# A change to a kernel

A Trainium2 kernel in raw Bass. Each change is traced through the code before it is run; then its result is given, and at the end why.

## The kernel

This version passes the check below. Parts that the changes do not touch are left out, as marked.

~~~python
from contextlib import ExitStack
import concourse.bass as bass
from concourse import mybir
ALU = mybir.AluOpType
ACT = mybir.ActivationFunctionType
AX = mybir.AxisListType.X
F32 = mybir.dt.float32
F32R = mybir.dt.float32r
BF16 = mybir.dt.bfloat16
I32 = mybir.dt.int32
P = 128
def macaron_kernel(nc, x_in, W_qkv, b_qkv, W_o, b_o, gate_w, w_up, w_down, expert_bias,
                   Wq, Wk, Wv, f_gate, f_up, f_down, out, stages=("moe0", "attn0", "moe1", "ffn0", "attn1", "ffn1")):
    NB, S, D = x_in.shape
    TPB = S // P
    NPAIR = NB // 2
    NE, HID, _ = w_up.shape
    CPE = HID // P
    CH = NE * CPE
    NPR = b_qkv.shape[0] // 3 // P
    DH = P // 2
    HD = NPR * P
    F = f_gate.shape[0]
    FT = -(-F // P)
# ... lines 25 to 31 left out
    with ctx:
        def sb(name, shape, dt=F32):
            return ctx.enter_context(nc.sbuf_tensor(name, shape, dt))
        def psum(name, shape, dt=F32):
# ... lines 36 to 38 left out
        def sems(prefix, names):
            return {n: sem(f"{prefix}_{n}") for n in names.split()}
        bank = [psum(f"bank{i}", [P, 512]) for i in range(8)]
        x = sb("x_res", [P, NB * TPB, D])
        ident = sb("ident", [P, P])
        ident_bf = sb("ident_bf", [P, P], BF16)
        upT_hi = sb("upT_hi", [P, CH, P], F32R)
        upT_lo = sb("upT_lo", [P, CH, P], F32R)
        downT = sb("downT", [P, CH, D])
        gateT_hi = sb("gateT_hi", [P, NE], F32R)
        gateT_lo = sb("gateT_lo", [P, NE], F32R)
        ebias = sb("ebias", [P, NE])
        tri = sb("tri", [P, NE, NE])
        pick = sb("pick", [3 * NE, NE, P], BF16)
# ... lines 53 to 55 left out
        bqk = sb("bqk", [P, NPR, 3])
        bv = sb("bv", [P, HD])
        woT = sb("woT", [P, NPR, D])
        bo = sb("bo", [P, 1])
        fgT = sb("fgT", [P, F])
        fuT = sb("fuT", [P, F])
        fdT = sb("fdT", [P, FT, D])
# ... lines 63 to 72 left out
        stage = carve((2 * CH + 1 + 3 * NPR + NPR) * P).rearrange("p (t d) -> p t d", d=P)
        fstage = carve(3 * FT * P)
        fs_v, fs_e = carve(3 * FT * P), carve(3 * FT * P)
# ... lines 76 to 79 left out
        f_x, f_xv, f_xe = carve(S), carve(S), carve(S)
        f_sg = [carve(F) for _ in range(2)]
        f_h = [carve(F) for _ in range(2)]
        f_v = [carve(F) for _ in range(2)]
        f_e = [carve(F) for _ in range(2)]
        f_q = [carve(FT * P) for _ in range(2)]
        f_xT = [carve(S), sb("f_xT1", [P, S])[:, :]]
        f_qT = [carve(FT * P).rearrange("p (c t) -> p c t", c=FT) for _ in range(2)]
        a_q = [carve(S) for _ in range(2)]
        a_k = [carve(S) for _ in range(2)]
        a_v = [carve(S).rearrange("p (t d) -> p t d", d=D) for _ in range(2)]
        a_p = [carve(S) for _ in range(2)]
        a_pT = [carve(S).rearrange("p (t d) -> p t d", d=D) for _ in range(2)]
        a_y = [carve(S) for _ in range(2)]
        NBK = 3 * FT * P // BLK
        bmax = [sb(f"bmax{i}", [P, NBK]) for i in range(2)]
        bscale = [sb(f"bscale{i}", [P, NBK]) for i in range(2)]
        bnudged = [sb(f"bnudged{i}", [P, NBK]) for i in range(2)]
        binv = [sb(f"binv{i}", [P, NBK]) for i in range(2)]
        xmax = sb("xmax", [P, S // BLK])
        xscale = sb("xscale", [P, S // BLK])
        xnudged = sb("xnudged", [P, S // BLK])
        xinv = sb("xinv", [P, S // BLK])
# ... lines 103 to 106 left out
        q_hi = [sb(f"q_hi{i}", [P, S], F32R) for i in range(2)]
        q_lo = [sb(f"q_lo{i}", [P, S], F32R) for i in range(2)]
        k_hi = [sb(f"k_hi{i}", [P, S], F32R) for i in range(2)]
        k_lo = [sb(f"k_lo{i}", [P, S], F32R) for i in range(2)]
# ... lines 111 to 114 left out
        zT = [sb(f"zT{i}", [P, S]) for i in range(2)]
# ... lines 116 to 120 left out
        yT_hi = [sb(f"yT_hi{i}", [P, S], F32R) for i in range(2)]
        yT_lo = [sb(f"yT_lo{i}", [P, S], F32R) for i in range(2)]
        exp_l = sb("exp_l", [P, TPB, NE])
        den = sb("den", [P, TPB, NE])
        score = sb("score", [P, TPB, NE])
        biased = sb("biased", [P, TPB, NE])
        beats = sb("beats", [P, TPB, NE, NE])
        ties = sb("ties", [P, TPB, NE, NE])
        rank = sb("rank", [P, TPB, NE])
        wsel = sb("wsel", [P, TPB, NE])
        wrest = sb("wrest", [P, TPB, NE])
        w3 = sb("w3", [P, TPB, 3, NE], BF16)
        w3T = [sb(f"w3T{i}", [3 * NE, S], BF16) for i in range(2)]
        wb = [sb(f"wb{i}", [P, S]) for i in range(2)]
# ... lines 135 to 143 stand in the diff
            "moe": "stat dch pch rstd yn yT hi lo logit expl pden srec pool redu rank w3 w3Tp w3T u t h d bc wb acc oT outT",
            "attn0": "dch stat pch rstd yn yT hi lo vp misc pq pk hiq hik loq lok s max exp inv vs z zc o oT outT",
            "ffn": "dch stat pch rstd yn yT xq xT g sg u hc0 hc1 hq hT hTc o acc pad",
            "attn1": "dch stat pch rstd yn yT yc pq qc pk kc pv vc s m max exp inv pt ptc o acc",
        }
        M = {}
        own = {}
        for name in stages:
            kind = name if name in kinds else name[:-1]
            if kind not in own:
                own[kind] = [sems(kind, kinds[kind]), 0]
# ... lines 155 to 179 stand in the diff
            blocks = y.shape[1] // BLK
            yb, vb, eb, qb = (t.rearrange("p (b k) -> p b k", k=BLK) for t in (y, val, exp, q))
            wide = [P, blocks, BLK]
            over = lambda t: t[:, 0:blocks].rearrange("p (b a) -> p b a", a=1).broadcast_to(wide)
            MAGIC = 1.5 * 2.0 ** 22
            return [
                lambda: vec.tensor_reduce(mx[:, 0:blocks], yb, AX, ALU.max, apply_absolute_value=True),
                lambda: vec.tensor_scalar(sc[:, 0:blocks], mx[:, 0:blocks], 1.0 / 6.0, 1e-12, ALU.mult, ALU.max),
                lambda: vec.tensor_scalar(nud[:, 0:blocks], sc[:, 0:blocks], 1.0 + 2.0 ** -21, None, ALU.mult),
                lambda: vec.reciprocal(inv[:, 0:blocks], nud[:, 0:blocks]),
                lambda: pool.tensor_tensor(vb, yb, over(inv), ALU.mult),
                lambda: vec.tensor_scalar(exp.bitcast(I32), val.bitcast(I32), 0x7F800000, None, ALU.bitwise_and),
                lambda: vec.tensor_scalar(exp, exp, 1.0, None, ALU.max),
                lambda: vec.scalar_tensor_tensor(val, exp, MAGIC, val, ALU.mult, ALU.add),
                lambda: vec.scalar_tensor_tensor(val, exp, -MAGIC, val, ALU.mult, ALU.add),
                lambda: pool.tensor_tensor(qb, vb, over(sc), ALU.mult),
# ... lines 196 to 218 stand in the diff
            for w, src in enumerate((Wq, Wk, Wv)):
                sp.dma_start(wqk1[:, w, :], src).then_inc(load["w1"], 16)
        def setup_gpsimd(pool):
            pool.memset(ident[:, :], 0.0).then_inc(setup["id_zero"], 1)
            pool.memset(tri[:, :, :], 1.0).then_inc(setup["id_zero"], 1)
            pool.memset(pick[:, :, :], 0.0).then_inc(setup["id_zero"], 1)
            pool.memset(mask_kq[:, :], 0.0).then_inc(setup["id_zero"], 1)
            pool.memset(mask_qk[:, :], 0.0).then_inc(setup["id_zero"], 1)
            pool.memset(minus_half[:, :], -0.5).then_inc(setup["consts"], 1)
            pool.wait_ge(setup["id_zero"], 5)
            pool.affine_select(out=ident[:, :], in_=ident[:, :], compare_op=ALU.not_equal, fill=1.0,
                               base=0, pattern=[[-1, P]], channel_multiplier=1).then_inc(setup["id"], 1)
            pool.affine_select(out=tri[:, :, :], in_=tri[:, :, :], compare_op=ALU.is_gt, fill=0.0,
                               base=0, pattern=[[1, NE], [-1, NE]], channel_multiplier=0).then_inc(setup["tri"], 1)
            pool.affine_select(out=mask_kq[:, :], in_=mask_kq[:, :], compare_op=ALU.is_ge, fill=NEG,
                               base=0, pattern=[[1, P]], channel_multiplier=-1).then_inc(setup["mask"], 1)
            pool.affine_select(out=mask_qk[:, :], in_=mask_qk[:, :], compare_op=ALU.is_ge, fill=NEG,
                               base=0, pattern=[[-1, P]], channel_multiplier=1).then_inc(setup["mask"], 1)
            for k in range(3):
                if k:
                    pool.wait_ge(setup["pick"], k)
                pool.affine_select(out=pick[:, :, :], in_=pick[:, :, :], compare_op=ALU.not_equal, fill=1.0,
# ... lines 241 to 310 stand in the diff
            for t in range(TPB):
                dve.wait_ge(s["dch"], T.of(links, n, t + 1))
                if t == 0:
                    dve.wait_ge(s["rstd"], T.of(1, n))
# ... lines 315 to 317 left out
        def ln_norm(dve, s, T, n):
            dve.wait_ge(s["rstd"], T.of(1, n + 1))
            dve.wait_ge(s["yT"], T.of(1, n))
            for t in range(TPB):
                nc.vector.tensor_scalar(yn[:, t, :], x[:, T.tile(n, t), :], mv[:, t, 0:1], rstd[:, t:t + 1],
                                        ALU.subtract, ALU.mult).then_inc(s["yn"], 1)
        def ln_rstd(pool, s, T, n, rms=False):
            links = 6 if rms else 1
            k = 0
            def link(ins):
                nonlocal k
                k += 1
                ins.then_inc(s["pch"], 1)
# ... lines 331 to 345 left out
        G = 2 * CH
# ... lines 347 to 359 left out
        def moe_vector(dve, name):
            s, base = M[name]
            LINKS = 8
            def prep_lo(T, n):
                dve.wait_ge(s["hi"], T.at(2, n + 1))
                nc.vector.tensor_tensor(yT_lo[n % 2][:, :], bank[7][:, :], yT_hi[n % 2][:, :].bitcast(F32),
                                        ALU.subtract).then_inc(s["lo"], 1)
            def prep_sigmoid(T, n):
# ... lines 368 to 370 left out
            def prep_rank(T, n):
                dve.wait_ge(s["pool"], T.at(2, n + 1))
                base = n * LINKS + TPB
                bi = biased[:, :, :].rearrange("p t (a e) -> p t a e", a=1).broadcast_to([P, TPB, NE, NE])
                bj = biased[:, :, :].rearrange("p t (e a) -> p t e a", a=1).broadcast_to([P, TPB, NE, NE])
                tr = tri[:, :, :].rearrange("p (a j) i -> p a j i", a=1).broadcast_to([P, TPB, NE, NE])
# ... lines 377 to 379 left out
                nc.vector.tensor_tensor(ties[:, :, :, :], ties[:, :, :, :], tr, ALU.mult).then_inc(s["dch"], 1)
# ... lines 381 to 385 left out
            def chunk(T, g):
                dve.wait_ge(s["u"], T.at(G, g + 1))
                dve.wait_ge(s["wb"], T.at(2 * NE, g // CPE + 1))
                dve.wait_ge(s["h"], T.at(G, max(0, g - 2)))
# ... lines 390 to 397 left out
            def body(T, last):
                for g in range(G):
                    for n, o in ((1, 0), (2, CH)):
# ... lines 401 to 406 left out
                        if g == o + 6:
                            prep_lo(T, n)
                        if g == o + 9:
                            prep_sigmoid(T, n)
# ... lines 411 to 424 stand in the diff
        def moe_gpsimd(pool, name):
            s, base = M[name]
            STEPS = 6
            def prep(T, n):
                k = 0
                def link(ins):
                    nonlocal k
                    k += 1
                    ins.then_inc(s["w3"], 1)
# ... lines 434 to 441 left out
                eb = ebias[:, :].rearrange("p (a e) -> p a e", a=1).broadcast_to([P, TPB, NE])
# ... lines 443 to 450 left out
                link(nc.gpsimd.tensor_tensor(wrest[:, :, :], wsel[:, :, :], w3[:, :, 0, :], ALU.subtract))
                alone(pool)
                link(nc.gpsimd.tensor_copy(w3[:, :, 1, :], wrest[:, :, :]))
                link(nc.gpsimd.tensor_tensor(wsel[:, :, :], wrest[:, :, :], w3[:, :, 1, :], ALU.subtract))
                alone(pool)
                nc.gpsimd.tensor_copy(w3[:, :, 2, :], wsel[:, :, :]).then_inc(s["rank"], 1)
                assert k == STEPS
            def body(T, last):
# ... lines 459 to 465 stand in the diff
            s, base = M[name]
            def prep_hi(T, n):
                act.wait_ge(s["yT"], T.at(2, n + 1))
                act.wait_ge(s["u"], T.at(G, max(0, (n - 1) * CH)))
                nc.scalar.activation(yT_hi[n % 2][:, :], bank[7][:, :], ACT.Copy).then_inc(s["hi"], 1)
            def prep_exp(T, n):
                act.wait_ge(s["logit"], T.at(2, n + 1))
                act.wait_ge(s["pden"], T.at(2, n))
                nc.scalar.activation(exp_l[:, :, :], bank[7][:, 0:TPB * NE], ACT.Exp, scale=-1.0).then_inc(s["expl"], 1)
            def prep_w3T(T, n):
                act.wait_ge(s["w3Tp"], T.at(2, n + 1))
                act.wait_ge(s["bc"], T.at(2 * NE, max(0, (n - 1) * NE)))
                nc.scalar.activation(w3T[n % 2][:, :], bank[7][0:3 * NE, 0:S // 2].bitcast(BF16), ACT.Copy).then_inc(s["w3T"], 1)
            def bcast(T, e):
                act.wait_ge(s["bc"], T.at(2 * NE, e + 1))
                act.wait_ge(s["t"], T.at(G, max(0, CPE * (e - 1))))
                nc.scalar.activation(wb[e % 2][:, :], bank[5][:, :], ACT.Copy).then_inc(s["wb"], 1)
            def square(T, g):
                act.wait_ge(s["t"], T.at(G, g + 1))
                act.wait_ge(s["d"], T.at(G, max(0, g - 2)))
                nc.scalar.activation(hbuf[g % 3][:, :], tbuf[g % 3][:, :], ACT.Square).then_inc(s["h"], 1)
            def evac(T, n):
                act.wait_ge(s["d"], T.at(G, (n + 1) * CH))
                act.wait_ge(s["outT"], T.at(2, n))
                nc.scalar.activation(oT[:, :], bank[3 + n][:, :], ACT.Copy, scale=0.5).then_inc(s["oT"], 1)
            def body(T, last):
                bcast(T, 0)
                for g in range(G):
                    for n, o in ((1, 0), (2, CH)):
                        if n == 2 and last:
                            continue
                        if g == o + 5:
                            prep_hi(T, n)
                        if g == o + 8:
                            prep_exp(T, n)
                        if g == o + 13:
                            prep_w3T(T, n)
                    if g % CPE == CPE - 1 and g + 1 < G:
                        bcast(T, (g + 1) // CPE)
# ... lines 505 to 513 stand in the diff
            s, base = M[name]
            def prep_transpose(T, n):
                pe.wait_ge(s["yn"], T.at(2 * TPB, (n + 1) * TPB))
                pe.wait_ge(s["w3T"], T.at(2, n))
                for t in range(TPB):
                    last = nc.tensor.transpose(bank[7][:, t * P:(t + 1) * P], yn[:, t, :], ident[:, :])
                last.then_inc(s["yT"], 1)
            def prep_logits(T, n):
                pe.wait_ge(s["lo"], T.at(2, n + 1))
                for t in range(TPB):
                    o = bank[7][:, t * NE:(t + 1) * NE]
                    ts = slice(t * P, (t + 1) * P)
                    nc.tensor.matmul(o, yT_hi[n % 2][:, ts], gateT_hi[:, :], start=True, stop=False)
                    nc.tensor.matmul(o, yT_hi[n % 2][:, ts], gateT_lo[:, :], start=False, stop=False)
                    last = nc.tensor.matmul(o, yT_lo[n % 2][:, ts], gateT_hi[:, :], start=False, stop=True)
                last.then_inc(s["logit"], 1)
            def prep_w3(T, n):
                pe.wait_ge(s["rank"], T.at(2, n + 1))
                pe.wait_ge(s["expl"], T.at(2, n + 1))
                dst = bank[7][0:3 * NE, 0:S // 2].bitcast(BF16)
                for t in range(TPB):
                    last = nc.tensor.transpose(dst[:, t * P:(t + 1) * P], w3[:, t, :, :].rearrange("p a e -> p (a e)"),
                                               ident_bf[:, :])
                last.then_inc(s["w3Tp"], 1)
            def bcast(T, e):
                if e % NE == 0:
                    pe.wait_ge(s["w3T"], T.at(2, e // NE + 1))
                pe.wait_ge(s["wb"], T.at(2 * NE, e))
                nc.tensor.matmul(bank[5][:, :], pick[:, e % NE, :], w3T[e // NE % 2][:, :], start=True, stop=True)\
                    .then_inc(s["bc"], 1)
            def up(T, g):
                n, c = g // CH, g % CH
                if c == 0:
                    pe.wait_ge(s["lo"], T.at(2, n + 1))
                pe.wait_ge(s["t"], T.at(G, max(0, g - 2)))
                o = bank[g % 3][:, :]
                nc.tensor.matmul(o, upT_hi[:, c, :], yT_hi[n][:, :], start=True, stop=False)
                nc.tensor.matmul(o, upT_hi[:, c, :], yT_lo[n][:, :], start=False, stop=False)
                nc.tensor.matmul(o, upT_lo[:, c, :], yT_hi[n][:, :], start=False, stop=True).then_inc(s["u"], 1)
            def down(T, g):
                n, c = g // CH, g % CH
                pe.wait_ge(s["h"], T.at(G, g + 1))
                if c == 0:
                    pe.wait_ge(s["oT"], T.at(2, 0))
                nc.tensor.matmul(bank[3 + n][:, :], downT[:, c, :], hbuf[g % 3][:, :], start=c == 0, stop=c == CH - 1)\
                    .then_inc(s["d"], 1)
            def out_transpose(T, n):
                pe.wait_ge(s["oT"], T.at(2, n + 1))
                pe.wait_ge(s["acc"], T.at(2, n))
                for t in range(TPB):
                    last = nc.tensor.transpose(bank[6][:, t * P:(t + 1) * P], oT[:, t * P:(t + 1) * P], ident[:, :])
                last.then_inc(s["outT"], 1)
            def body(T, last):
                bcast(T, 0)
                for g in range(G):
                    for n, o in ((1, 0), (2, CH)):
                        if n == 2 and last:
                            continue
                        if g == o + 4:
                            prep_transpose(T, n)
                        if g == o + 7:
                            prep_logits(T, n)
                        if g == o + 12:
                            prep_w3(T, n)
                    up(T, g)
                    if g % CPE == CPE - 1 and g + 1 < G:
                        bcast(T, (g + 1) // CPE)
                    if g >= 2:
# ... lines 582 to 593 stand in the diff
            body(Turn(0, batches, base), True, False)
            with eng.Fori(1, n - 1) as i:
                body(Turn(i, batches, base), False, False)
            body(Turn(n - 1, batches, base), False, True)
        def active(jj, count, first, last):
            return (jj >= 0 or not first) and jj < count
        def before(k, first):
            return max(0, k) if first else k
        G0 = 2 * NPR
# ... lines 603 to 606 left out
        def attn0_tensor(pe):
            s = M["attn0"]
            def transposes(T, n, use):
                pe.wait_ge(s["yn"], T.of(TPB, n + 1))
                pe.wait_ge(s["misc"], use)
                for t in range(TPB):
                    last = nc.tensor.transpose(bank[7][:, t * P:(t + 1) * P], yn[:, t, :], ident[:, :])
                last.then_inc(s["yT"], 1)
            def v_group(T, n, j, use):
                t, half = j % TPB, j // TPB
                if j == 0:
                    pe.wait_ge(s["lo"], T.of(1, n + 1))
                pe.wait_ge(s["misc"], use)
                ts, hs = slice(t * P, (t + 1) * P), slice(half * S, (half + 1) * S)
# ... lines 621 to 624 left out
            def project(T, g, c):
                n, p = g // NPR, g % NPR
                if p == 0 and c == 0:
                    pe.wait_ge(s["lo"], T.of(1, n + 1))
                pe.wait_ge(s["lok" if c else "loq"], T.at(G0, g))
                ws = slice(p * P, (p + 1) * P)
# ... lines 631 to 635 left out
            def scores(T, g, m, first):
# ... lines 637 to 642 left out
                rows, ks, qs = slice(h * DH, (h + 1) * DH), slice(kt * P, (kt + 1) * P), slice(kt * P, S)
                o = bank[c % 3][:, 0:S - kt * P]
                kh, kl, qh, ql = (t[g % 2][rows, u] for t, u in ((k_hi, ks), (k_lo, ks), (q_hi, qs), (q_lo, qs)))
# ... lines 646 to 649 left out
            def attend(T, g, kt):
# ... lines 651 to 654 left out
                for h in range(2):
                    last = nc.tensor.matmul(bank[5][h * DH:(h + 1) * DH, kt * P:S], vscaled[g % 2][:, 2 * kt + h, :],
# ... lines 657 to 659 left out
            def output(T, g):
                p = g % NPR
                pe.wait_ge(s["zc"], T.at(G0, g + 1))
                if p == 0:
                    pe.wait_ge(s["oT"], T.at(2, g // NPR))
                nc.tensor.matmul(bank[6][:, :], woT[:, p, :], zT[g % 2][:, :], start=p == 0, stop=p == NPR - 1)\
                    .then_inc(s["o"], 1)
            def out_transpose(T, n, use, split):
                pe.wait_ge(s["oT"], T.at(2, n + 1))
                pe.wait_ge(s["misc"], use)
                pe.wait_ge(s["lo"], T.at(2, split))
                for t in range(TPB):
                    last = nc.tensor.transpose(bank[7][:, t * P:(t + 1) * P], oT[:, t * P:(t + 1) * P], ident[:, :])
                last.then_inc(s["outT"], 1)
            def body(T, first, last_turn):
# ... lines 675 to 679 left out
                for g in range(G0):
                    for m in range(T0):
# ... lines 682 to 686 left out
                        if m == 1 and g == NPR + 1 and not last_turn:
                            transposes(T, 2, misc(0))
                        if m == 1 and g == NPR + 2:
# ... lines 690 to 698 left out
                        if m in (3, 6) and NPR + 3 <= g < NPR + 3 + VG // 2 and not last_turn:
                            v_group(T, 2, 2 * (g - NPR - 3) + m // 6, misc())
                        if m >= T0 - TPB and (g >= 1 or not first):
                            attend(T, g - 1, m - (T0 - TPB))
                if last_turn:
                    output(T, G0 - 2)
                    for kt in range(TPB):
                        attend(T, G0 - 1, kt)
                    output(T, G0 - 1)
# ... lines 708 to 713 stand in the diff
            project(Turn(0), 0, 0)
            project(Turn(0), 0, 1)
            steps(pe, 2, body)
        def attn0_vector(dve):
            s = M["attn0"]
            def split_y(T, n):
                dve.wait_ge(s["hi"], T.of(1, n + 1))
                nc.vector.tensor_tensor(yT_lo[n % 2][:, :], bank[7][:, :], yT_hi[n % 2][:, :].bitcast(F32), ALU.subtract)\
                    .then_inc(s["lo"], 1)
            def v_bias(T, n, j):
                t, half = j % TPB, j // TPB
                dve.wait_ge(s["vp"], T.of(VG, n, j + 1))
                if j == 0:
                    dve.wait_ge(s["vs"], T.at(G0, max(0, (n - 1) * NPR)))
                nc.vector.tensor_tensor(v[n % 2][:, t, half * S:(half + 1) * S], bank[7][:, :],
                                        bv[:, half * S:(half + 1) * S], ALU.add).then_inc(s["misc"], 1)
            def split(T, g, c):
                dve.wait_ge(s["hik" if c else "hiq"], T.at(G0, g + 1))
                hi, lo = (k_hi, k_lo) if c else (q_hi, q_lo)
                nc.vector.scalar_tensor_tensor(lo[g % 2][:, :], bank[3 + c][:, :], bqk[:, g % NPR, c:c + 1],
                                               hi[g % 2][:, :].bitcast(F32), ALU.add, ALU.subtract)\
                    .then_inc(s["lok" if c else "loq"], 1)
            def tile_max(T, g, m):
                c = T0 * g + m
                dve.wait_ge(s["s"], T.at(T0 * G0, c + 1))
                nc.vector.tensor_reduce(nmax[g % 2][:, m:m + 1], bank[c % 3][:, 0:S - m // 2 * P], AX, ALU.max, negate=True)\
# ... lines 740 to 748 left out
            def body(T, first, last_turn):
                for g in range(G0):
                    for m in range(T0):
                        tile_max(T, g, m)
                        if m == 1:
# ... lines 754 to 757 left out
                            if g == NPR and not last_turn:
# ... lines 759 to 761 left out
                        if m == 5 and g == NPR and not last_turn:
# ... lines 763 to 765 left out
                        if m == 3 and g == NPR + 1 and not last_turn:
                            split_y(T, 2)
                        if m == 3 and g == NPR + 2:
# ... lines 769 to 771 left out
                        if m == 3 and (g + 1 < G0 or not last_turn):
                            split(T, g + 1, 0)
                        if m == 5 and (g + 1 < G0 or not last_turn):
                            split(T, g + 1, 1)
                        if m in (4, 7) and 3 <= g < 3 + VG // 2:
                            v_bias(T, 1, 2 * (g - 3) + m // 7)
                        if m in (4, 7) and NPR + 3 <= g < NPR + 3 + VG // 2 and not last_turn:
                            v_bias(T, 2, 2 * (g - NPR - 3) + m // 7)
                if last_turn:
                    inverse(T, G0 - 1)
                    add_out(T, 1)
# ... lines 783 to 788 stand in the diff
            split(Turn(0), 0, 0)
            split(Turn(0), 0, 1)
            steps(dve, 2, body)
            dve.wait_ge(s["misc"], NB * (1 + VG))
            nc.vector.engine_nop().then_inc(done["attn0"], 1)
        def attn0_scalar(act):
            s = M["attn0"]
            def round_y(T, n):
                act.wait_ge(s["yT"], T.of(1, n + 1))
                act.wait_ge(s["pk"], T.at(G0, max(0, (n - 1) * NPR)))
                nc.scalar.activation(yT_hi[n % 2][:, :], bank[7][:, :], ACT.Copy).then_inc(s["hi"], 1)
            def rounded(T, g, c):
                act.wait_ge(s["pk" if c else "pq"], T.at(G0, g + 1))
                hi = k_hi if c else q_hi
                nc.scalar.activation(hi[g % 2][:, :], bank[3 + c][:, :], ACT.Identity, bias=bqk[:, g % NPR, c:c + 1])\
                    .then_inc(s["hik" if c else "hiq"], 1)
            def exponent(T, g, m, first):
# ... lines 806 to 809 left out
                nc.scalar.activation(prob[g % 2][:, h, ROWS[kt]:ROWS[kt + 1]], bank[c % 3][:, 0:S - kt * P], ACT.Exp,
                                     bias=nmax[g % 2][:, m:m + 1], accum_out=sums[g % 2][:, m:m + 1]).then_inc(s["exp"], 1)
            def copy_z(T, g, first):
                act.wait_ge(s["z"], T.at(G0, g + 1))
                act.wait_ge(s["o"], T.at(G0, before(g - 1, first)))
                nc.scalar.activation(zT[g % 2][:, :], bank[5][:, :], ACT.Copy).then_inc(s["zc"], 1)
            def evac(T, n):
                act.wait_ge(s["o"], T.at(G0, (n + 1) * NPR))
                act.wait_ge(s["outT"], T.at(2, n))
                nc.scalar.activation(oT[:, :], bank[6][:, :], ACT.Identity, bias=bo[:, :]).then_inc(s["oT"], 1)
            def body(T, first, last_turn):
                for g in range(G0):
                    for m in range(T0):
# ... lines 823 to 827 left out
                        if m == 2 and g == NPR + 1 and not last_turn:
# ... lines 829 to 833 left out
                        if m == 5 and g == NPR + 1:
# ... lines 835 to 841 left out
            act.wait_ge(after("attn0"), 1)
# ... lines 843 to 845 left out
            steps(act, 2, body)
        def attn0_gpsimd(pool):
            s = M["attn0"]
            def scale_v(T, g, first):
                pool.wait_ge(s["inv"], T.at(G0, g + 1))
                if g % NPR == 0:
                    pool.wait_ge(s["misc"], T.at(MISC, 2 * VG if g else VG if first else VG - 1))
                vp = v[g // NPR][:, :, g % NPR * P:(g % NPR + 1) * P].rearrange("p t (h d) -> p t h d", d=DH)
                ri = rinv[g % 2][:, :].rearrange("p (t h a) -> p t h a", h=2, a=1).broadcast_to([P, TPB, 2, DH])
# ... lines 855 to 865 left out
            pool.wait_ge(after("attn0"), 1)
# ... lines 867 to 883 left out
        def ffn_vector(dve, name):
            s, base = M[name]
            def x_step(T, n, k):
                if k:
                    dve.wait_ge(s["xq"], T.of(QSTEPS, n, k))
# ... lines 889 to 926 left out
            dve.wait_ge(after(name), 1)
            for b in range(2):
                nc.vector.memset(f_q[b][:, F:FT * P], 0.0).then_inc(s["pad"], 1)
# ... lines 930 to 936 left out
            nc.vector.engine_nop().then_inc(done[name], 1)
        def ffn_gpsimd(pool, name):
            s, base = M[name]
            def x_part(T, n, k):
                pool.wait_ge(s["xq"], T.of(QSTEPS, n, k))
# ... lines 942 to 961 left out
            pool.wait_ge(after(name), 1)
# ... lines 963 to 967 left out
        def ffn_scalar(act, name):
            s, base = M[name]
            def copy_x(T, n):
                act.wait_ge(s["yT"], T.of(1, n + 1))
                act.wait_ge(s["u"], T.at(JF, max(0, (n - 1) * TPB)))
                nc.scalar.activation(f_xT[n % 2], bank[7][:, :], ACT.Copy).then_inc(s["xT"], 1)
            def silu(T, j, first):
# ... lines 975 to 977 left out
                nc.scalar.activation(f_sg[j % 2], bank[j % 2][:, 0:F], ACT.Silu).then_inc(s["sg"], 1)
# ... lines 979 to 994 left out
            act.wait_ge(after(name), 1)
            copy_x(Turn(0, 2, base), 0)
            steps(act, 2, body, base)
        def ffn_tensor(pe, name):
            s, base = M[name]
            def transpose_x(T, n):
                pe.wait_ge(s["xq"], T.of(QSTEPS, n + 1))
# ... lines 1002 to 1005 left out
            def gate_up(T, j, first):
# ... lines 1007 to 1009 left out
                xt = f_xT[j // TPB][:, j % TPB * P:(j % TPB + 1) * P]
                if j >= 2 or not first:
                    pe.wait_ge(s["sg"], T.at(JF, j - 1))
                nc.tensor.matmul(bank[b][:, 0:F], xt, fgT[:, :], start=True, stop=True).then_inc(s["g"], 1)
                if j >= 2 or not first:
                    pe.wait_ge(s[f"hc{b}"], chain_at(T, j - 2, 1))
                nc.tensor.matmul(bank[2 + b][:, 0:F], xt, fuT[:, :], start=True, stop=True).then_inc(s["u"], 1)
# ... lines 1017 to 1022 left out
            def down(T, j, first):
# ... lines 1024 to 1042 left out
            pe.wait_ge(after(name), 1)
            pe.wait_ge(s["pad"], 2 * (base // NPAIR + 1))
# ... lines 1045 to 1047 left out
        def attn1_tensor(pe):
# ... lines 1049 to 1113 left out
            pe.wait_ge(after("attn1"), 1)
# ... lines 1115 to 1119 left out
        def attn1_vector(dve):
# ... lines 1121 to 1158 left out
            dve.wait_ge(after("attn1"), 1)
# ... lines 1160 to 1163 left out
            steps(dve, 2, body)
            dve.wait_ge(s["acc"], NB * TPB)
            nc.vector.engine_nop().then_inc(done["attn1"], 1)
        def attn1_scalar(act):
            s = M["attn1"]
            def copy_y(T, n):
                act.wait_ge(s["yT"], T.of(1, n + 1))
                nc.scalar.activation(a_y[n % 2], bank[7][:, :], ACT.Copy).then_inc(s["yc"], 1)
            def copy_q(T, n):
                act.wait_ge(s["pq"], T.of(1, n + 1))
                nc.scalar.activation(a_q[n % 2], bank[5][:, :], ACT.Copy).then_inc(s["qc"], 1)
            def exponent(T, j, first):
# ... lines 1176 to 1181 left out
                nc.scalar.activation(a_p[b][:, 0:w], bank[b][:, 0:w], ACT.Exp, scale=SCALE, bias=a_max[b][:, 1:2],
                                     accum_out=a_sum[b][:, :]).then_inc(s["exp"], 1)
            def copy_p(T, j, first):
# ... lines 1185 to 1188 left out
                nc.scalar.activation(a_pT[j % 2][:, 0:w, :], bank[2 + j % 2][:, 0:w * P].rearrange("p (t d) -> p t d", d=P),
                                     ACT.Copy).then_inc(s["ptc"], 1)
# ... lines 1191 to 1202 left out
            act.wait_ge(after("attn1"), 1)
            copy_y(Turn(0), 0)
            copy_q(Turn(0), 0)
            steps(act, 2, body)
        def attn1_gpsimd(pool):
# ... lines 1208 to 1211 left out
                    ln_rstd(pool, s, T, 2)
            pool.wait_ge(after("attn1"), 1)
            ln_rstd(pool, s, Turn(0), 0)
            steps(pool, 2, body)
        block = ctx.enter_context(nc.Block())
# ... lines 1217 to 1223 stand in the diff
        @block.gpsimd
        def _(pool):
            setup_gpsimd(pool)
            for name in stages:
                if name.startswith("moe"):
                    moe_gpsimd(pool, name)
                if name == "attn0":
                    attn0_gpsimd(pool)
                if name.startswith("ffn"):
                    ffn_gpsimd(pool, name)
                if name == "attn1":
# ... lines 1235 to 1241 stand in the diff
                if name == "attn0":
                    attn0_scalar(act)
                if name.startswith("ffn"):
                    ffn_scalar(act, name)
                if name == "attn1":
# ... lines 1247 to 1253 stand in the diff
                if name == "attn0":
                    attn0_vector(dve)
                if name.startswith("ffn"):
                    ffn_vector(dve, name)
                if name == "attn1":
# ... lines 1259 to 1265 stand in the diff
                if name == "attn0":
                    attn0_tensor(pe)
                if name.startswith("ffn"):
                    ffn_tensor(pe, name)
                if name == "attn1":
# ... lines 1271 to 1275 left out
def kernel(**inputs):
# ... lines 1277 to 1282 left out
    for name in _INS:
        a = _np.ascontiguousarray(inputs[name])
        arrays[f"in_{name}_dram"] = a
        args.append(nc.dram_tensor(f"in_{name}_dram", a.shape, _mybir.dt.from_np(a.dtype), kind="ExternalInput").ap())
    for i, (shape, dtype) in enumerate(_OUTS):
        dt = _mybir.dt.from_np(_np.dtype(dtype))
        args.append(nc.dram_tensor(f"out_{i}_dram", shape, dt, kind="ExternalOutput").ap())
# ... lines 1290 to 1293 left out
~~~

## The check

Each version is built for the chip and then run in the instruction-level simulator with its race detector on. The run must end, and the outputs must be finite and agree with the reference within bounds. A version can fail by a data race, a semaphore race, a deadlock, NaN or inf, wrong values, a read of memory that it has not written, or a refusal by the build. The simulator fills memory that was never written with NaN and refuses most reads of bytes that still belong to an earlier tile.

## Change 1, to the kernel above

~~~diff
--- before.py
+++ after.py
@@ -135,9 +135,9 @@
         tbuf = [sb(f"tbuf{i}", [P, S]) for i in range(3)]
         hbuf = [sb(f"hbuf{i}", [P, S]) for i in range(3)]
         oT = sb("oT", [P, S])
-        load = sems("load", "x up down gate bias qkv wo f w1")
-        setup = sems("setup", "id_zero id consts tri pick mask tr hi done pad fq bv bvc")
-        done = sems("done", " ".join(["setup"] + list(stages)))
+        load = sems("load", "x0 x up down gate bias qkv wo f w1")
+        setup = sems("setup", "id_zero id consts tri pick mask tr hi lo pad fq bv bvc")
+        done = sems("done", " ".join(stages))
         stored = sem("stored")
         passed = sem("passed")
         kinds = {
@@ -155,25 +155,31 @@
             M[name] = own[kind][0] if name in kinds else tuple(own[kind])
             own[kind][1] += NPAIR
         def after(name):
-            i = stages.index(name)
-            return done[stages[i - 1]] if i else done["setup"]
+            return done[stages[stages.index(name) - 1]]
         def alone(eng):
             eng.sem_inc(passed, 1)
-        def setup_groups():
-            for g in range(CH // 4):
-                yield [stage[:, 4 * g + k, :] for k in range(4)], upT_hi[:, 4 * g:4 * g + 4, :], upT_lo[:, 4 * g:4 * g + 4, :], load["up"]
-            for g in range(CH // 4):
-                yield [stage[:, CH + 4 * g + k, :] for k in range(4)], downT[:, 4 * g:4 * g + 4, :], None, load["down"]
-            yield [stage[0:NE, 2 * CH, :]], gateT_hi[:, :], gateT_lo[:, :], load["gate"]
+        def weight_groups():
             flat_hi, flat_lo = (w[:, :, :].rearrange("p c n -> p (c n)") for w in (qkvT_hi, qkvT_lo))
-            for g in range(3 * NPR // 4):
-                cols = slice(g * S, (g + 1) * S)
-                yield [stage[:, Q0 + 4 * g + k, :] for k in range(4)], flat_hi[:, cols], flat_lo[:, cols], load["qkv"]
-            for g in range(NPR // 4):
-                yield [stage[:, O0 + 4 * g + k, :] for k in range(4)], woT[:, 4 * g:4 * g + 4, :], None, load["wo"]
-            for w, dst in enumerate((fgT[:, :], fuT[:, :])):
-                yield [fstage[0:min(P, F - t * P), (w * FT + t) * P:(w * FT + t + 1) * P] for t in range(FT)], dst, None, None
-            yield [fstage[:, (2 * FT + t) * P:(2 * FT + t + 1) * P] for t in range(FT)], fdT[:, :, :], None, None
+            router = [([stage[0:NE, 2 * CH, :]], gateT_hi[:, :], gateT_lo[:, :], load["gate"], 16)]
+            up = [([stage[:, 4 * g + k, :] for k in range(4)], upT_hi[:, 4 * g:4 * g + 4, :], upT_lo[:, 4 * g:4 * g + 4, :],
+                   load["up"], 16) for g in range(CH // 4)]
+            down = [([stage[:, CH + 4 * g + k, :] for k in range(4)], downT[:, 4 * g:4 * g + 4, :], None, load["down"], 16)
+                    for g in range(CH // 4)]
+            qkv = [([stage[:, Q0 + 4 * g + k, :] for k in range(4)], flat_hi[:, g * S:(g + 1) * S], flat_lo[:, g * S:(g + 1) * S],
+                    load["qkv"], 48) for g in range(3 * NPR // 4)]
+            wo = [([stage[:, O0 + 4 * g + k, :] for k in range(4)], woT[:, 4 * g:4 * g + 4, :], None, load["wo"], 16)
+                  for g in range(NPR // 4)]
+            fp4 = [([fstage[0:min(P, F - t * P), (w * FT + t) * P:(w * FT + t + 1) * P] for t in range(FT)], dst, None,
+                    setup["fq"], QSTEPS) for w, dst in enumerate((fgT[:, :], fuT[:, :]))]
+            fp4 += [([fstage[:, (2 * FT + t) * P:(2 * FT + t + 1) * P] for t in range(FT)], fdT[:, :, :], None,
+                     setup["fq"], QSTEPS)]
+            return router + up, down, qkv + wo, fp4
+        QSTEPS = 10
+        PARTS = [len(part) for part in ([0] * (1 + CH // 4), [0] * (CH // 4), [0] * NPR, [0] * 3)]
+        def numbered(part):
+            n0 = sum(PARTS[:part])
+            return [(n0 + i, bank[7] if part == 3 else bank[(n0 + i) % 4], group)
+                    for i, group in enumerate(weight_groups()[part])]
         Q0 = 2 * CH + 1
         O0 = Q0 + 3 * NPR
         def quant_steps(vec, pool, y, val, exp, q, mx, sc, nud, inv):
@@ -196,23 +202,23 @@
             ]
         def setup_sync(sp):
             xt = x_in.rearrange("b (t p) d -> p (b t) d", p=P)
-            sp.dma_start(x[:, 0:TPB, :], xt[:, 0:TPB, :]).then_inc(load["x"], 16)
+            sp.dma_start(x[:, 0:TPB, :], xt[:, 0:TPB, :]).then_inc(load["x0"], 16)
+            sp.dma_start(stage[0:NE, 2 * CH, :], gate_w).then_inc(load["gate"], 16)
             sp.dma_start(stage[:, 0:CH, :], w_up.rearrange("e (c p) d -> p (e c) d", p=P)).then_inc(load["up"], 16)
+            sp.dma_start(ebias[:, :], expert_bias.rearrange("(a e) -> a e", a=1).broadcast_to([P, NE])).then_inc(load["bias"], 16)
             sp.dma_start(stage[:, CH:2 * CH, :].rearrange("p (e c) h -> p e (c h)", c=CPE),
                          w_down.rearrange("e p h -> p e h")).then_inc(load["down"], 16)
-            sp.dma_start(stage[0:NE, 2 * CH, :], gate_w).then_inc(load["gate"], 16)
-            sp.dma_start(ebias[:, :], expert_bias.rearrange("(a e) -> a e", a=1).broadcast_to([P, NE])).then_inc(load["bias"], 16)
             wq = W_qkv.rearrange("(p r c) m -> c r p m", r=P, c=3)
             for c in range(3):
                 sp.dma_start(stage[:, Q0 + c * NPR:Q0 + (c + 1) * NPR, :], wq[c]).then_inc(load["qkv"], 16)
             sp.dma_start(stage[:, O0:O0 + NPR, :].rearrange("p t d -> p (t d)"), W_o).then_inc(load["wo"], 16)
+            sp.dma_start(x[:, TPB:, :], xt[:, TPB:, :]).then_inc(load["x"], 16)
             for w, src in enumerate((f_gate, f_up)):
                 for t in range(FT):
                     rows = min(P, F - t * P)
                     sp.dma_start(fstage[0:rows, (w * FT + t) * P:(w * FT + t + 1) * P], src[t * P:t * P + rows, :])\
                       .then_inc(load["f"], 16)
             sp.dma_start(fstage[:, 2 * FT * P:2 * FT * P + F], f_down).then_inc(load["f"], 16)
-            sp.dma_start(x[:, TPB:, :], xt[:, TPB:, :]).then_inc(load["x"], 16)
             with nc.allow_non_contiguous_dma("a few hundred biases"):
                 sp.dma_start(bqk[:, :, :], b_qkv.rearrange("(p r c) -> r p c", r=P, c=3)).then_inc(load["w1"], 16)
                 sp.dma_start(bo[:, :], b_o.rearrange("(d a) -> d a", a=1)).then_inc(load["w1"], 16)
@@ -241,70 +247,45 @@
                                    base=-k * NE, pattern=[[-1, NE], [0, P]], channel_multiplier=1).then_inc(setup["pick"], 1)
             pool.wait_ge(setup["id"], 1)
             pool.tensor_copy(ident_bf[:, :], ident[:, :]).then_inc(setup["id"], 1)
-        def setup_tensor(pe):
-            pe.wait_ge(setup["id"], 2)
-            for n, (tiles, hi, lo, loaded) in enumerate(setup_groups()):
-                if loaded is None:
-                    pe.wait_ge(setup["fq"], QSTEPS)
-                else:
-                    pe.wait_ge(loaded, 48 if loaded is load["qkv"] else 16)
-                if n >= 4:
-                    pe.wait_ge(setup["hi"], n - 3)
-                    pe.wait_ge(setup["done"], n - 3)
+        def weights_tensor(pe, part):
+            for n, b, (tiles, hi, lo, ready, count) in numbered(part):
+                pe.wait_ge(ready, count)
+                back = 1 if part == 3 else 4
+                if n >= back:
+                    pe.wait_ge(setup["hi"], n - back + 1)
+                    if part < 3:
+                        pe.wait_ge(setup["lo"], n - back + 1)
                 for k, tile in enumerate(tiles):
                     rows = tile.shape[0]
-                    last = nc.tensor.transpose(bank[n % 4][:, k * P:k * P + rows], tile, ident[0:rows, 0:rows])
+                    last = nc.tensor.transpose(b[:, k * P:k * P + rows], tile, ident[0:rows, 0:rows])
                 last.then_inc(setup["tr"], 1)
-            pe.wait_ge(load["w1"], 16 * 5)
-            for p in range(NPR):
-                last = nc.tensor.matmul(bank[4 + p // 4][:, p % 4 * P:(p % 4 + 1) * P], bqk[:, p, 2:3].broadcast_to([P, P]),
-                                        ident[:, :], start=p % 4 == 0, stop=p % 4 == 3, skip_group_check=True)
-            last.then_inc(setup["bv"], 1)
-        QSTEPS = 10
-        def setup_scalar(act):
-            for n, (tiles, hi, lo, loaded) in enumerate(setup_groups()):
+        def weights_scalar(act, part):
+            for n, b, (tiles, hi, lo, ready, count) in numbered(part):
                 act.wait_ge(setup["tr"], n + 1)
                 width = sum(t.shape[0] for t in tiles)
-                src = bank[n % 4][:, 0:width]
+                nc.scalar.activation(hi, b[:, 0:width], ACT.Copy).then_inc(setup["hi"], 1)
+        def weights_vector(dve, part):
+            for n, b, (tiles, hi, lo, ready, count) in numbered(part):
+                dve.wait_ge(setup["hi"], n + 1)
+                width = sum(t.shape[0] for t in tiles)
                 if lo is not None:
-                    nc.scalar.activation(hi, src, ACT.Copy).then_inc(setup["hi"], 1)
+                    ins = nc.vector.tensor_tensor(lo, b[:, 0:width], hi.bitcast(F32), ALU.subtract)
                 else:
-                    nc.scalar.activation(hi, src, ACT.Copy).then_inc(setup["hi"], 1)
-        def setup_vector(dve):
+                    ins = nc.vector.engine_nop()
+                ins.then_inc(setup["lo"], 1)
+        def pad_vector(dve):
             rest = F - (FT - 1) * P
             nc.vector.memset(fstage[rest:P, (FT - 1) * P:FT * P], 0.0).then_inc(setup["pad"], 1)
             nc.vector.memset(fstage[rest:P, (2 * FT - 1) * P:2 * FT * P], 0.0).then_inc(setup["pad"], 1)
             nc.vector.memset(fstage[:, 2 * FT * P + F:3 * FT * P], 0.0).then_inc(setup["pad"], 1)
-            dve.wait_ge(load["bias"], 16)
-            groups = list(setup_groups())
-            split = [n for n, g in enumerate(groups) if g[2] is not None]
-            for n, (tiles, hi, lo, loaded) in enumerate(groups):
-                if n == split[-1] + 1:
-                    dve.wait_ge(load["f"], 16 * (2 * FT + 1))
-                    dve.wait_ge(setup["pad"], 3)
-                    steps = quant_steps(nc.vector, nc.vector, fstage, fs_v, fs_e, fstage, bmax[0], bscale[0], bnudged[0], binv[0])
-                    assert len(steps) == QSTEPS
-                    for k, step in enumerate(steps):
-                        step().then_inc(setup["fq"], 1)
-                        dve.wait_ge(setup["fq"], k + 1)
-                dve.wait_ge(setup["hi"], n + 1)
-                width = sum(t.shape[0] for t in tiles)
-                if lo is not None:
-                    ins = nc.vector.tensor_tensor(lo, bank[n % 4][:, 0:width], hi.bitcast(F32), ALU.subtract)
-                else:
-                    ins = nc.vector.engine_nop()
-                ins.then_inc(setup["done"], 1)
-            dve.wait_ge(setup["bv"], 1)
-            for h in range(NPR // 4):
-                nc.vector.tensor_copy(bv[:, h * S:(h + 1) * S], bank[4 + h][:, :]).then_inc(setup["bvc"], 1)
-            dve.wait_ge(setup["bvc"], NPR // 4)
-            dve.wait_ge(setup["done"], n + 1)
-            dve.wait_ge(load["x"], 32)
-            dve.wait_ge(setup["tri"], 1)
-            dve.wait_ge(setup["mask"], 2)
-            dve.wait_ge(setup["pick"], 3)
-            dve.wait_ge(setup["consts"], 1)
-            nc.vector.engine_nop().then_inc(done["setup"], 1)
+        def quantise_vector(dve, k):
+            if k == 0:
+                dve.wait_ge(load["f"], 16 * (2 * FT + 1))
+                dve.wait_ge(setup["pad"], 3)
+            else:
+                dve.wait_ge(setup["fq"], k)
+            quant_steps(nc.vector, nc.vector, fstage, fs_v, fs_e, fstage, bmax[0], bscale[0], bnudged[0], binv[0])[k]()\
+                .then_inc(setup["fq"], 1)
         def ln_stats(dve, s, T, n, links):
             for t in range(TPB):
                 nc.vector.bn_stats(st6[:, t, :], x[:, T.tile(n, t), :]).then_inc(s["dch"], 1)
@@ -411,14 +392,27 @@
                         if g == o + 11:
                             prep_rank(T, n)
                     chunk(T, g)
+                    if name == stages[0] and last and 3 <= g < 3 + 2 * QSTEPS and g % 2:
+                        quantise_vector(dve, (g - 3) // 2)
                     if g == CH + 4:
                         add_out(T, 0)
+                if name == stages[0] and last:
+                    weights_vector(dve, 3)
                 add_out(T, 1)
-            dve.wait_ge(after(name), 1)
+            if name == stages[0]:
+                dve.wait_ge(load["x0"], 16)
+            else:
+                dve.wait_ge(after(name), 1)
             ln_stats(dve, s, Turn(0, 2, base), 0, LINKS)
             ln_norm(dve, s, Turn(0, 2, base), 0)
-            for step in (prep_lo, prep_sigmoid, prep_rank):
+            for part, step in enumerate((prep_lo, prep_sigmoid, prep_rank)):
+                if name == stages[0]:
+                    weights_vector(dve, part)
+                    if part == 2:
+                        dve.wait_ge(setup["tri"], 1)
                 step(Turn(0, 2, base), 0)
+            if name == stages[0]:
+                dve.wait_ge(load["x"], 16)
             turns(dve, body, base)
             dve.wait_ge(s["acc"], Turn(NPAIR, 2, base).of(1, 0))
             nc.vector.engine_nop().then_inc(done[name], 1)
@@ -459,7 +453,11 @@
                 prep(T, 1)
                 if not last:
                     prep(T, 2)
-            pool.wait_ge(after(name), 1)
+            if name == stages[0]:
+                pool.wait_ge(setup["consts"], 1)
+                pool.wait_ge(load["bias"], 16)
+            else:
+                pool.wait_ge(after(name), 1)
             prep(Turn(0, 2, base), 0)
             turns(pool, body, base)
         def moe_scalar(act, name):
@@ -505,9 +503,14 @@
                     square(T, g)
                     if g == CH + 2:
                         evac(T, 0)
+                    if name == stages[0] and last and g == G - 4:
+                        weights_scalar(act, 3)
                 evac(T, 1)
-            act.wait_ge(after(name), 1)
-            for step in (prep_hi, prep_exp, prep_w3T):
+            if name != stages[0]:
+                act.wait_ge(after(name), 1)
+            for part, step in enumerate((prep_hi, prep_exp, prep_w3T)):
+                if name == stages[0]:
+                    weights_scalar(act, part)
                 step(Turn(0, 2, base), 0)
             turns(act, body, base)
         def moe_tensor(pe, name):
@@ -582,12 +585,22 @@
                         down(T, g - 2)
                     if g == CH + 3:
                         out_transpose(T, 0)
+                    if name == stages[0] and last and g == G - 4:
+                        weights_tensor(pe, 3)
                 down(T, G - 2)
                 down(T, G - 1)
                 out_transpose(T, 1)
-            pe.wait_ge(after(name), 1)
-            for step in (prep_transpose, prep_logits, prep_w3):
+            if name == stages[0]:
+                pe.wait_ge(setup["id"], 2)
+            else:
+                pe.wait_ge(after(name), 1)
+            for part, step in enumerate((prep_transpose, prep_logits, prep_w3)):
+                if name == stages[0]:
+                    weights_tensor(pe, part)
                 step(Turn(0, 2, base), 0)
+            if name == stages[0]:
+                pe.wait_ge(setup["lo"], sum(PARTS[:3]))
+                pe.wait_ge(setup["pick"], 3)
             turns(pe, body, base)
         def steps(eng, batches, body, base=0):
             n = NB // batches
@@ -708,6 +721,13 @@
                     out_transpose(T, 1, misc(), 2)
                 assert use == MISC + 1 - VG if last_turn else use == MISC
             pe.wait_ge(after("attn0"), 1)
+            pe.wait_ge(load["w1"], 16 * 5)
+            for p in range(NPR):
+                last = nc.tensor.matmul(bank[p // 4][:, p % 4 * P:(p % 4 + 1) * P], bqk[:, p, 2:3].broadcast_to([P, P]),
+                                        ident[:, :], start=p % 4 == 0, stop=p % 4 == 3, skip_group_check=True)
+            last.then_inc(setup["bv"], 1)
+            pe.wait_ge(setup["mask"], 2)
+            pe.wait_ge(setup["bvc"], NPR // 4)
             transposes(Turn(0), 0, 0)
             for j in range(VG):
                 v_group(Turn(0), 0, j, j)
@@ -783,6 +803,10 @@
             dve.wait_ge(after("attn0"), 1)
             ln_stats(dve, s, Turn(0), 0, A_LINKS)
             ln_norm(dve, s, Turn(0), 0)
+            dve.wait_ge(setup["bv"], 1)
+            for h in range(NPR // 4):
+                nc.vector.tensor_copy(bv[:, h * S:(h + 1) * S], bank[h][:, :]).then_inc(setup["bvc"], 1)
+            dve.wait_ge(setup["bvc"], NPR // 4)
             split_y(Turn(0), 0)
             for j in range(VG):
                 v_bias(Turn(0), 0, j)
@@ -1217,7 +1241,7 @@
         @block.sync
         def _(sp):
             setup_sync(sp)
-            sp.wait_ge(done[stages[-1]] if stages else done["setup"], 1)
+            sp.wait_ge(done[stages[-1]], 1)
             ot = out.rearrange("b (t p) d -> p (b t) d", p=P)
             sp.dma_start(ot, x[:, :, :]).then_inc(stored, 16)
             sp.wait_ge(stored, 16)
@@ -1235,7 +1259,6 @@
                     attn1_gpsimd(pool)
         @block.scalar
         def _(act):
-            setup_scalar(act)
             for name in stages:
                 if name.startswith("moe"):
                     moe_scalar(act, name)
@@ -1247,7 +1270,7 @@
                     attn1_scalar(act)
         @block.vector
         def _(dve):
-            setup_vector(dve)
+            pad_vector(dve)
             for name in stages:
                 if name.startswith("moe"):
                     moe_vector(dve, name)
@@ -1259,7 +1282,6 @@
                     attn1_vector(dve)
         @block.tensor
         def _(pe):
-            setup_tensor(pe)
             for name in stages:
                 if name.startswith("moe"):
                     moe_tensor(pe, name)
~~~

### Trace

**Step 1: the hunks.**
- Semaphores: `load["x0"]` added, `setup["done"]` becomes `setup["lo"]`, `done["setup"]` removed.
- `weight_groups`/`PARTS`/`numbered`: parts 0 to 2 use banks 0 to 3, part 3 uses bank 7.
- `setup_sync`: DMA order; the two x loads get separate semaphores.
- Setup functions become `weights_*`, `pad_vector`, `quantise_vector`; the final block of waits goes.
- moe vector, gpsimd, scalar, tensor: parts placed between the prep steps; part 3 and quantisation in the last turn of `stages[0]`.
- attn0: the bv matmuls move to banks 0 and 1, copies on DVE.
- Blocks: setup calls dropped, `pad_vector` kept.

**Step 2: numbering.** The sizes are not printed. `prep_w3T` at `CH + 13` needs CH above 13; CH = 16, NPR = 8 fit. PARTS is then 5, 4, 8, 3. The real lists are 1+4, 4, 6+2, 3, so indices run 0-4, 5-8, 9-16, 17-19. `Q0`, `O0` and `QSTEPS` are set before any call.

**Step 3: banks in parts 0 to 2.** PE at n = 4 waits hi >= 1 and lo >= 1 before rewriting bank 0; at n = 16 it waits 13 and 13, and group 12 was the last user of bank 0. DVE reads a bank only after `wait_ge(setup["hi"], n + 1)`, so ACT has left it. Groups without lo give an `engine_nop` increment, which keeps the count. Then `pe.wait_ge(setup["lo"], sum(PARTS[:3]))` is lo >= 17, before `up(T, 0)` writes bank 0.

**Step 4: can the interleaving block?** PE part 0 stops at n = 4 on lo >= 1. DVE reaches part 0 after `ln_stats` and `ln_norm`, which need x0 and `rstd` from Pool; Pool waits consts and bias, neither from PE. DVE part 0 needs hi 5, ACT needs tr 5: given. Next `prep_transpose`, `prep_hi`, `prep_lo`. PE part 1 waits at most hi 5, lo 5, met by part 0. ACT takes part 1 (tr 9), then `prep_exp`, whose logits PE issues once `prep_lo` is done. PE part 2 at n = 13 wants lo >= 10, which DVE gives after `prep_sigmoid`; its exponent comes from ACT, fed by logits that PE issued before part 2. At n = 16 it wants lo 13, and DVE moves as hi moves. `prep_w3` wants `rank`, which follows `prep_rank` after DVE part 2. DVE part 2 needs hi 17, and ACT needs tr 17 for it. No cycle appears in the printed waits.

**Step 5: readers of the router weights.** `prep_logits` reads gateT_hi and gateT_lo, group 0. PE passed lo >= 1 at n = 4, and lo follows hi. upT is groups 1 to 4, downT 5 to 8, qkvT and woT 9 to 16; the lo >= 17 wait precedes the first `up`. attn0's weights are read by the same PE after that wait.

**Step 6: part 3 in the last turn.** DVE runs quantise at g = 3, 5, ..., 21, giving k = 0 to 9. Step 0 waits `load["f"]` at its full total and pad 3; each later step waits fq >= k. That is ten increments, matching QSTEPS. PE at g = 28 waits fq >= 10, after `up(28)`; DVE needs u 22 for g = 21. Is bank 7 free then? Its last user in this turn is `prep_w3T` on ACT. PE at g = 15 ran `bcast(T, 8)`, which waits w3T at 2 for the turn, so ACT's read is over. Batch 2's prep is skipped when last.

Group 17 waits hi >= 17; group 18 waits hi >= 18, so ACT has copied group 17 out of bank 7; group 19 waits 19. No lo wait is needed, because all three have `lo` None and DVE never reads bank 7 there.

ACT reaches `weights_scalar(act, 3)` after `square(28)`. That needs t 29, hence u 29 (issued), wb 15 from ACT's bcast(14) at g = 27, and h 26. It also needs d >= 26, given by `down(25)`. PE has nothing outstanding that ACT lacks. DVE at g = 29 waits for PE, which waits only for ACT. This closes.

**Step 7: publication of the FFN weights.** DVE's `weights_vector(dve, 3)` waits hi up to 20 before `add_out(T, 1)` and the `done[name]` nop. The ACT writes of fgT, fuT and fdT are covered when ffn engines pass their gate.

**Step 8: removed waits, one by one.**
- x: `load["x0"]` before `ln_stats` of tiles 0 to TPB-1; `load["x"]` at 16 before `turns`, where batch 1 is first read. Each semaphore has one DMA, so no mixed completion can meet the wait.
- tri: DVE waits before `prep_rank`. pick: PE waits 3 before `bcast`. consts, bias: Pool. id: PE waits 2.
- mask: PE waits 2 in attn0. Attn0 score lines are left out; a mask reader fed by PE is ordered after this.
- w1: PE waits 80, five DMAs (bqk, bo, three projections). ACT's `rounded` reads bqk only after pq or pk, which PE issues later; DVE's `split` follows hiq/hik; `evac` reads bo after `o`.
- `after` would index -1 for `stages[0]`, but all four moe engines test `name == stages[0]`; the default order starts with moe0.

**Step 9: bv in attn0.** PE writes banks 0 and 1 after done["moe0"]. Their last moe readers were DVE chunks, finished before that nop. DVE waits bv >= 1, copies, waits bvc >= 2; PE waits bvc >= 2 before any later matmul. DVE's earlier `ln_norm` needs only Pool, so no circle. Banks 0 and 1 now carry set written-bits from `up`. Could p = 1 to 3, with `start=False`, add to old sums? The Trainium skill's PSUM page says a first matmul clears the bits of the whole 2 KiB bank on the quadrants written; p = 0 writes all 128 partitions with start True, and p = 4 does so for bank 1. The others overwrite.

**Step 10: lifetime of the staging memory.** fstage, fs_v and fs_e now live to the end of moe0. The printed moe buffers (tbuf, hbuf, oT, w3, exp_l, wb, yT_hi) are separate `sb` tensors; the f_ and a_ carves are used after moe0. The lines for yn and the arena itself are left out, so an overlap there cannot be checked. `bmax[0]` and its companions serve the quantisation before ffn uses them.

**Step 11: weighing.** No fault is found. The riskiest new access is PE writing bank 7 at g = G - 4, closed by the w3T wait in `bcast(T, NE)` together with the hi >= n wait. The next is the reuse of banks 0 and 1 for bv, closed by the bvc wait and the bank-wide clear. The forecast is a pass, with residual doubt in the hidden lines.

Verdict before the run: it passes the check (chance of passing: 86 in 100).

### Result

The version passed the check.

## Why change 1 passed

A near version failed with a semaphore race:

~~~text
SemaphoreRace: SP (I-61) increments semaphore 100:load_x from 16 to 32 and is not ordered after DVE (I-4455)'s wait for it >= 16, which can be met by SP (I-52) (incremented it to 16) and also by this update: on hardware the wait may pass after either.
~~~

From that version to this one:

~~~diff
--- before.py
+++ after.py
@@ -136,5 +136,5 @@
         hbuf = [sb(f"hbuf{i}", [P, S]) for i in range(3)]
         oT = sb("oT", [P, S])
-        load = sems("load", "x up down gate bias qkv wo f w1")
+        load = sems("load", "x0 x up down gate bias qkv wo f w1")
         setup = sems("setup", "id_zero id consts tri pick mask tr hi lo pad fq bv bvc")
         done = sems("done", " ".join(stages))
@@ -203,5 +203,5 @@
         def setup_sync(sp):
             xt = x_in.rearrange("b (t p) d -> p (b t) d", p=P)
-            sp.dma_start(x[:, 0:TPB, :], xt[:, 0:TPB, :]).then_inc(load["x"], 16)
+            sp.dma_start(x[:, 0:TPB, :], xt[:, 0:TPB, :]).then_inc(load["x0"], 16)
             sp.dma_start(stage[0:NE, 2 * CH, :], gate_w).then_inc(load["gate"], 16)
             sp.dma_start(stage[:, 0:CH, :], w_up.rearrange("e (c p) d -> p (e c) d", p=P)).then_inc(load["up"], 16)
@@ -254,5 +254,6 @@
                 if n >= back:
                     pe.wait_ge(setup["hi"], n - back + 1)
-                    pe.wait_ge(setup["lo"], n - back + 1)
+                    if part < 3:
+                        pe.wait_ge(setup["lo"], n - back + 1)
                 for k, tile in enumerate(tiles):
                     rows = tile.shape[0]
@@ -400,5 +401,5 @@
                 add_out(T, 1)
             if name == stages[0]:
-                dve.wait_ge(load["x"], 16)
+                dve.wait_ge(load["x0"], 16)
             else:
                 dve.wait_ge(after(name), 1)
@@ -412,5 +413,5 @@
                 step(Turn(0, 2, base), 0)
             if name == stages[0]:
-                dve.wait_ge(load["x"], 32)
+                dve.wait_ge(load["x"], 16)
             turns(dve, body, base)
             dve.wait_ge(s["acc"], Turn(NPAIR, 2, base).of(1, 0))
~~~

The easiest place to break is the start of moe0, where statistics now begin before all of x has landed. The second x load stays behind the MoE and first attention weights (it moves ahead of the FFN weight loads), and DVE first waits only for tiles `0:TPB`. One load increments `load["x0"]` and the other `load["x"]`. Each gets 16 from a single DMA, so `dve.wait_ge(load["x0"], 16)` before `ln_stats` and `dve.wait_ge(load["x"], 16)` before `turns` can each be met by one load only.

The near version put both on `load["x"]` with waits of 16 and 32. Its message says that DVE (I-4455)'s wait for >= 16 could be met by SP (I-52) or by SP (I-61), which raises the semaphore to 32. These are the two x loads: in `setup_sync` no other DMA increments `load["x"]`, and the second x load is the ninth DMA after the first, as 61 is nine after 52. That rule comes from the message. The Trainium skill's DMA page gives the chip's reason: engine completions of two DMAs in flight on one semaphore mix, and an intermediate count does not show which bytes landed.

`if part < 3:` guards a second risk. With an unconditional lo wait, PE at group 18 would want lo 18. DVE gives that only after its last chunk, which needs a later `up` from PE. This would likely be a deadlock (not run; the message does not reach it).

The trace in hindsight. The forecast was right. Step 8 decided it with "Each semaphore has one DMA", and step 6 covered the part 3 waits. Step 6 said no lo wait is needed, without adding that one would likely block. Step 2's CH = 16 and NPR = 8, and the expert count and chunks per expert used in step 6, are guesses, since the sizes are not printed. Step 9's claim that the last moe readers of banks 0 and 1 were DVE chunks, and step 10's arena layout, rest on left-out lines. The pass settles both doubts for the simulator only; the chip is not run.

To carry over. When a load is split so that compute starts on its first part, check that each partial wait uses a semaphore that no DMA outside its count increments, unless that increment is ordered after the wait or after the increments that the wait counts. When work moves into one engine's loop, check that none of its waits needs an increment that another engine gives only after its own loop, if that loop still waits for the first engine.
